# A change to a kernel

A Trainium2 kernel in Tile. Each change is traced through the code before it is run; then its result is given, and at the end why.

## The kernel

This version passes the check below. Lines that stand in the diff are not repeated here, as marked.

~~~python
from contextlib import ExitStack
from itertools import chain
import concourse.bass as bass
import concourse.tile as tile
from concourse import mybir
from concourse._compat import with_exitstack
# ... lines 7 to 12 stand in the diff
PSUM = bass.MemoryType.PSUM
DRAM = bass.MemoryType.DRAM
P = 128
C = 256
KC = C // P
L = 1024
HL = 512
NG = 16
HEADS, DH = 4, 32
INNER = HEADS * DH
NJ = L // P
DI = 512
ND = DI // P
# ... lines 26 to 31 stand in the diff
    ("b_out", KC), ("b_ff2", KC), ("g1", KC), ("beta1", KC), ("g2", KC), ("beta2", KC),
    ("b_ff1", 1), ("conv_b", ND), ("dt_b", ND), ("D", ND),
    ("conv_w", ND * CONV), ("rel_h", KC * 32), ("rel_w", KC * 32), ("A_log", ND * NS),
):
    _COLS[_name] = (_n, _w)
    _n += _w
NV = _n
@with_exitstack
def attention_then_scan_kernel(
    ctx: ExitStack,
    tc: tile.TileContext,
    x: bass.AP,
    pos: bass.AP,
    w_qk: bass.AP,
    w_v: bass.AP,
    w_out: bass.AP,
    w_ff1: bass.AP,
    w_ff2: bass.AP,
    w_gate: bass.AP,
    w_in: bass.AP,
    w_x: bass.AP,
    w_dt: bass.AP,
    w_o: bass.AP,
    gate_bias: bass.AP,
    vecs: bass.AP,
    out: bass.AP,
):
    nc = tc.nc
    B = x.shape[0]
# ... lines 61 to 121 stand in the diff
        return wide.tile([P, L + 2 + CONV], F32, name=name, tag="wide")[:, :n]
    def hwork(name):
# ... lines 124 to 211 stand in the diff
                    nc.tensor.matmul(
# ... lines 213 to 223 stand in the diff
                    nc.tensor.matmul(
# ... lines 225 to 258 stand in the diff
                        i = hf * (NJ // 2) + c
# ... lines 260 to 342 stand in the diff
                for k in range(KC):
                    nc.tensor.matmul(
# ... lines 345 to 367 stand in the diff
                for d in range(ND):
                    nc.tensor.matmul(
# ... lines 370 to 496 stand in the diff
    import numpy as np
    import concourse.bacc as bacc
    from concourse.bass_utils import run_bass_kernel_spmd
    a0 = {k[8:]: np.asarray(v) for k, v in inputs.items() if k.startswith("L0_conv_")}
    a1 = {k[8:]: np.asarray(v) for k, v in inputs.items() if k.startswith("L1_conv_")}
    x = np.asarray(inputs["x"])
    B = x.shape[0]
    def by_part(v, k):
        return v.reshape(k, P, -1).transpose(1, 0, 2).reshape(P, -1)
    qkv = a0["w_qkv"].reshape(C, 3, HEADS, DH)
    parts = {
        "b_out": by_part(a0["b_out"], KC), "b_ff2": by_part(a0["b_ff2"], KC),
        "g1": by_part(a0["g1"], KC), "beta1": by_part(a0["beta1"], KC),
        "g2": by_part(a0["g2"], KC), "beta2": by_part(a0["beta2"], KC),
        "b_ff1": by_part(a0["b_ff1"], 1),
        "conv_b": by_part(a1["conv_b"], ND), "dt_b": by_part(a1["dt_proj_b"], ND),
        "D": by_part(a1["D"], ND), "conv_w": by_part(a1["conv_w"], ND),
        "rel_h": by_part(a1["rel_h"], KC), "rel_w": by_part(a1["rel_w"], KC),
        "A_log": by_part(a1["A_log"], ND),
    }
    arrays = {
        "x": x.reshape(B, C, L),
        "pos": a0["pos_embedding"][0].T,
        "w_qk": qkv[:, :2].transpose(0, 2, 1, 3).reshape(C, 2 * INNER),
        "w_v": qkv[:, 2].reshape(C, INNER),
        "w_out": a0["w_out"],
        "w_ff1": a0["w_ff1"],
        "w_ff2": a0["w_ff2"],
        "w_gate": a1["gate_w"].transpose(1, 2, 0),
        "w_in": a1["in_proj_w"].T,
        "w_x": a1["x_proj_w"].T,
        "w_dt": a1["dt_proj_w"].T,
        "w_o": a1["out_proj_w"].T,
        "gate_bias": a1["gate_b"][None],
        "vecs": np.concatenate([parts[n] for n in _COLS], axis=1),
    }
    arrays = {f"in_{k}_dram": np.ascontiguousarray(v) for k, v in arrays.items()}
    nc = bacc.Bacc("TRN2", target_bir_lowering=False, num_devices=1)
    args = [
        nc.dram_tensor(k, v.shape, mybir.dt.from_np(v.dtype), kind="ExternalInput").ap()
        for k, v in arrays.items()
    ]
    args.append(nc.dram_tensor("out_0_dram", (B, C, L), F32, kind="ExternalOutput").ap())
    with tile.TileContext(nc) as tc:
        attention_then_scan_kernel(tc, *args)
    r = run_bass_kernel_spmd(nc, [arrays], core_ids=[0])
    return r.results[0]["out_0_dram"].reshape(x.shape)
~~~

## The check

Each version is built for the chip and then run in the instruction-level simulator with its race detector on. The run must end, and the outputs must be finite and agree with the reference within bounds. A version can fail by a data race, a semaphore race, a deadlock, NaN or inf, wrong values, a read of memory that it has not written, or a refusal by the build. The simulator fills memory that was never written with NaN and refuses most reads of bytes that still belong to an earlier tile. Tile gives a tile its slot at its first write; tiles of one tag take their slots in the order in which the code first writes them, while other ready work may be reordered; a deadlock over slots is found when the kernel is built.

## Change 1, to the kernel above

~~~diff
--- before.py
+++ after.py
@@ -7,6 +7,7 @@
 from concourse.bass import ds, ts
 from concourse.masks import make_identity
 F32 = mybir.dt.float32
+BF16 = mybir.dt.bfloat16
 AF = mybir.ActivationFunctionType
 ALU = mybir.AluOpType
 AX = mybir.AxisListType
@@ -26,6 +27,10 @@
 NS = 64
 RANK = 16
 CONV = 4
+TB = 256
+NT = L // TB
+SLOTS = 32
+UNITS = ND * NT * 2 * 8
 _COLS = {}
 _n = 0
 for _name, _w in (
@@ -61,61 +66,21 @@
     def pool(name, bufs, **kw):
         return ctx.enter_context(tc.tile_pool(name=name, bufs=bufs, **kw))
     const = pool("const", 1)
-    xres = pool("xres", 2)
-    xpads = pool("xpads", 2)
-    wide = pool("wide", 10)
-    upool = pool("upool", 2 * ND)
-    dtp = pool("dtp", 1)
-    dels = pool("dels", 2)
+    wts = pool("wts", 1)
+    wide = pool("wide", 8)
     half = pool("half", 4)
-    ptp = pool("ptp", 3)
+    pcp = pool("pcp", 2)
+    ptp = pool("ptp", 4)
     small = pool("small", 2)
-    scan = pool("scan", 2)
-    bcd = pool("bcd", 2, space=DRAM)
-    mm = pool("mm", 3, space=PSUM)
+    dutp = pool("dutp", 5)
+    blk = pool("blk", 2)
+    hst = pool("hst", 1)
+    dram = pool("dram", 2, space=DRAM)
+    dram1 = pool("dram1", 1, space=DRAM)
+    aps = pool("aps", 4, space=PSUM)
+    yps = pool("yps", 1, space=PSUM)
     accp = pool("accp", 1, space=PSUM)
-    yps = pool("yps", 1, space=PSUM)
-    vec = const.tile([P, NV], F32, name="vec")
-    nc.sync.dma_start(vec, vecs)
-    def col(name, i=0, n=1):
-        o, w = _COLS[name]
-        assert i + n <= w
-        return vec[:, o + i : o + i + n]
-    def weight(name, src, k):
-        t = const.tile([P, k, src.shape[-1]], F32, name=name)
-        nc.sync.dma_start(t, src.rearrange("(k p) e -> p k e", p=P))
-        return t
-    wqk_s = weight("wqk_s", w_qk, KC)
-    wv_s = weight("wv_s", w_v, KC)
-    wout_s = weight("wout_s", w_out, 1)
-    wff1_s = weight("wff1_s", w_ff1, KC)
-    wff2_s = weight("wff2_s", w_ff2, 1)
-    win_s = weight("win_s", w_in, KC)
-    wx_s = weight("wx_s", w_x, ND)
-    wo_s = weight("wo_s", w_o, ND)
-    wg_s = const.tile([P, KC, 3, C], F32, name="wg_s")
-    nc.sync.dma_start(wg_s, w_gate.rearrange("(k p) t o -> p k t o", p=P))
-    wdt_s = const.tile([RANK, DI], F32, name="wdt_s")
-    nc.sync.dma_start(wdt_s, w_dt)
-    gate_b = const.tile([P, HL], F32, name="gate_b")
-    for q in range(2):
-        nc.sync.dma_start(gate_b[:, ts(q, C)], gate_bias.partition_broadcast(P))
-    ident = const.tile([P, P], F32, name="ident")
-    make_identity(nc, ident)
-    fold = const.tile([P, 2, P], F32, name="fold")
-    nc.vector.memset(fold, 0.0)
-    for i in range(2):
-        for j in range(2):
-            nc.vector.tensor_copy(
-                fold[ts(j, 64), i, ts(i, 64)], ident[ts(j, 64), ts(j, 64)]
-            )
-    avg = const.tile([P, P], F32, name="avg")
-    nc.vector.memset(avg, 1.0 / C)
-    eps = const.tile([P, 1], F32, name="eps")
-    nc.vector.memset(eps, 1e-5)
-    a_neg = const.tile([P, ND * NS], F32, name="a_neg")
-    nc.scalar.activation(a_neg, col("A_log", 0, ND * NS), AF.Exp)
-    nc.vector.tensor_scalar(a_neg, a_neg, -1.0, None, ALU.mult)
+    mm = pool("mm", 2, space=PSUM)
     def psum(name, dims=P):
         return mm.tile([P, HL], F32, name=name, tag="mm")[:dims]
     def work(name, n=L):
@@ -124,88 +89,183 @@
         return half.tile([P, HL], F32, name=name, tag="half")
     def hs(h):
         return ts(h, HL)
+    vec = const.tile([P, NV], F32, name="vec")
+    nc.sync.dma_start(vec, vecs)
+    def col(name, i=0, n=1):
+        o, w = _COLS[name]
+        assert i + n <= w
+        return vec[:, o + i : o + i + n]
+    gate_b = const.tile([P, HL], F32, name="gate_b")
+    for q in range(2):
+        nc.sync.dma_start(gate_b[:, ts(q, C)], gate_bias.partition_broadcast(P))
+    ident = const.tile([P, P], F32, name="ident")
+    make_identity(nc, ident)
+    avg = const.tile([P, P], F32, name="avg")
+    nc.vector.memset(avg, 1.0 / C)
+    eps = const.tile([P, 1], F32, name="eps")
+    nc.vector.memset(eps, 1e-5)
+    cwh = const.tile([P, ND * CONV], F32, name="cwh")
+    nc.vector.tensor_scalar(cwh, col("conv_w", 0, ND * CONV), 0.5, None, ALU.mult)
+    cbh = const.tile([P, ND], F32, name="cbh")
+    nc.vector.tensor_scalar(cbh, col("conv_b", 0, ND), 0.5, None, ALU.mult)
+    a_neg = work("a_neg", ND * NS)
+    nc.scalar.activation(a_neg, col("A_log", 0, ND * NS), AF.Exp)
+    nc.vector.tensor_scalar(a_neg, a_neg, -1.0, None, ALU.mult)
+    acol = const.tile([P, DI // 2], F32, name="acol")
+    for k in range(ND):
+        ps = psum("acol_ps")
+        for j in range(2):
+            nc.tensor.matmul(
+                ps[ts(j, NS), :64], a_neg[:, ts(k, NS)], ident[:, j:P:2], start=True, stop=True
+            )
+        nc.scalar.copy(acol[:, ts(k, 64)], ps[:, :64])
+    pick = const.tile([96, 16, 2, NS], BF16, name="pick")
+    for p in range(3):
+        r = ts(p, 32)
+        v = ident[r, r].rearrange("p (i j) -> p i j", j=2)
+        nc.vector.tensor_copy(pick[r], v.unsqueeze(3).to_broadcast([32, 16, 2, NS]))
+    par = const.tile([P, 2], F32, name="par")
+    turn = const.tile([P, 32], F32, name="turn")
+    grid = ident.rearrange("p (g r) -> p g r", g=4)
+    for j in range(2):
+        nc.vector.tensor_reduce(par[:, j : j + 1], grid[:, :, j:16:2], AX.XY, ALU.add)
+    nc.vector.tensor_tensor(
+        turn.rearrange("p (g c) -> p g c", g=4), grid[:, :, 0:16:2], grid[:, :, 1:16:2], ALU.add
+    )
+    cd = const.tile([P, TB // 8, P], F32, name="cd")
+    nc.vector.memset(cd, 0.0)
+    yb = yps.tile([P, HL], F32, name="yb")
+    nc.vector.memset(yb, 0.0)
+    hbuf = [hst.tile([P, SLOTS, TB], F32, name=f"h{h}", tag=f"h{h}") for h in range(2)]
+    rel = dram1.tile([C, L], F32, name="rel", tag="rel")
+    for k in range(KC):
+        t = work("rel_s").rearrange("p (i j) -> p i j", j=32)
+        rh = col("rel_h", 32 * k, 32).unsqueeze(1).to_broadcast([P, 32, 32])
+        rw = col("rel_w", 32 * k, 32).unsqueeze(2).to_broadcast([P, 32, 32])
+        nc.vector.tensor_copy(t, rh)
+        nc.vector.tensor_tensor(t, t, rw, ALU.add)
+        nc.sync.dma_start(rel[ts(k, P), :], t)
+    def weights(*specs):
+        w = wts.tile([P, 4672], F32, name="w", tag="w")
+        at, views = 0, []
+        for src, k in specs:
+            n = src.shape[-1]
+            if k == 0:
+                v = w[: src.shape[0], at : at + n]
+                nc.sync.dma_start(v, src)
+                at += n
+            else:
+                v = w[:, at : at + k * n].rearrange("p (k e) -> p k e", k=k)
+                nc.sync.dma_start(v, src.rearrange("(k p) e -> p k e", p=P))
+                at += k * n
+            views.append(v)
+        return views
     def grouped(ap):
         return ap.rearrange("p (h g t) -> p h g t", g=NG, t=2)
     def over_group(s):
         return s.unsqueeze(1).unsqueeze(3).to_broadcast([P, L // (2 * NG), NG, 2])
     def group_norm(src, dst):
-        def mean_of(parts, name):
-            s = small.tile([P, KC, NG], F32, name=f"{name}_s", tag=f"{name}_s")
-            for k in range(KC):
-                view = parts[k].rearrange("p (h g t) -> p g h t", g=NG, t=2)
-                nc.vector.tensor_reduce(s[:, k, :], view, AX.XY, ALU.add)
+        def sum_of(part, s, k):
+            view = part.rearrange("p (h g t) -> p g h t", g=NG, t=2)
+            nc.vector.tensor_reduce(s[:, k, :], view, AX.XY, ALU.add)
+        def mean_of(s, name):
             m = psum(f"{name}_ps")[:, :NG]
             for k in range(KC):
                 nc.tensor.matmul(m, avg, s[:, k, :], start=(k == 0), stop=(k == KC - 1))
             return m
         per = C / (C * L / NG)
-        m = mean_of(src, "gn_m")
-        mean = small.tile([P, NG], F32, name="gn_mean", tag="gn_mean")
-        nc.vector.tensor_scalar(mean, m, per, None, ALU.mult)
-        yield
-        sq = []
+        s = small.tile([P, KC, NG], F32, name="gn_s", tag="gn_s")
         for k in range(KC):
-            nc.vector.tensor_tensor(
-                grouped(dst[k]), grouped(src[k]), over_group(mean), ALU.subtract
-            )
+            sum_of(src[k], s, k)
+            yield
+        m = mean_of(s, "gn_m")
+        yield
+        nc.vector.tensor_scalar(m, m, per, None, ALU.mult)
+        s = small.tile([P, KC, NG], F32, name="gn_q", tag="gn_s")
+        for k in range(KC):
+            nc.vector.tensor_tensor(grouped(dst[k]), grouped(src[k]), over_group(m), ALU.subtract)
+            yield
             q = work("gn_sq")
             nc.scalar.activation(q, dst[k], AF.Square)
-            sq.append(q)
-            yield
-        v = mean_of(sq, "gn_v")
-        rstd = small.tile([P, NG], F32, name="gn_rstd", tag="gn_rstd")
-        nc.scalar.activation(rstd, v, AF.Ln, bias=eps, scale=per)
-        nc.scalar.activation(rstd, rstd, AF.Exp, scale=-0.5)
+            yield
+            sum_of(q, s, k)
+            yield
+        v = mean_of(s, "gn_v")
+        yield
+        nc.scalar.activation(v, v, AF.Ln, bias=eps, scale=per)
+        nc.scalar.activation(v, v, AF.Exp, scale=-0.5)
         yield
         for k in range(KC):
-            nc.vector.tensor_tensor(
-                grouped(dst[k]), grouped(dst[k]), over_group(rstd), ALU.mult
-            )
+            nc.vector.tensor_tensor(grouped(dst[k]), grouped(dst[k]), over_group(v), ALU.mult)
             yield
     def layer_norm(src, dst, g, b):
+        vs = []
         for h in range(2):
             m = psum("ln_m")
             for k in range(KC):
                 nc.tensor.matmul(m, avg, src[k][:, hs(h)], start=(k == 0), stop=(k == KC - 1))
-            v = psum("ln_v")
+            yield
+            qs = []
             for k in range(KC):
                 d = dst[k][:, hs(h)]
                 nc.vector.tensor_tensor(d, src[k][:, hs(h)], m, ALU.subtract)
+            yield
+            for k in range(KC):
                 q = hwork("ln_sq")
-                nc.scalar.activation(q, d, AF.Square)
-                nc.tensor.matmul(v, avg, q, start=(k == 0), stop=(k == KC - 1))
-            r = hwork("ln_r")
-            nc.scalar.activation(r, v, AF.Ln, bias=eps)
-            nc.scalar.activation(r, r, AF.Exp, scale=-0.5)
-            yield
+                nc.scalar.activation(q, dst[k][:, hs(h)], AF.Square)
+                qs.append(q)
+            yield
+            v = psum("ln_v")
+            for k in range(KC):
+                nc.tensor.matmul(v, avg, qs[k], start=(k == 0), stop=(k == KC - 1))
+            vs.append(v)
+            yield
+        for v in vs:
+            nc.scalar.activation(v, v, AF.Ln, bias=eps)
+        for v in vs:
+            nc.scalar.activation(v, v, AF.Exp, scale=-0.5)
+        yield
+        for h in range(2):
             for k in range(KC):
                 d = dst[k][:, hs(h)]
-                nc.vector.scalar_tensor_tensor(d, d, col(g, k), r, ALU.mult, ALU.mult)
-                nc.vector.tensor_scalar(d, d, col(b, k), None, ALU.add)
+                nc.vector.tensor_tensor(d, d, vs[h], ALU.mult)
+            yield
+        for h in range(2):
+            for k in range(KC):
+                d = dst[k][:, hs(h)]
+                nc.scalar.activation(d, d, AF.Identity, bias=col(b, k), scale=col(g, k))
             yield
     state = [dict() for _ in range(B)]
+    def load_x(b, src):
+        xs = []
+        for k in range(KC):
+            t = work("xs")
+            nc.sync.dma_start(t, src[ts(k, P), :])
+            xs.append(t)
+        return xs
+    def store(dst, tiles):
+        for k, t in enumerate(tiles):
+            nc.sync.dma_start(dst[ts(k, P), :], t)
     def attention_layer(b):
-        X = xres.tile([P, KC, L], F32, name="X", tag="X")
-        state[b]["X"] = X
-        nc.gpsimd.dma_start(X, x[b].rearrange("(k p) l -> p k l", p=P))
-        tok = []
-        for k in range(KC):
-            t = work("tok")
-            nc.gpsimd.dma_start(t, pos[ts(k, P), :])
-            tok.append(t)
-        yield
-        xs = [X[:, k, :] for k in range(KC)]
+        wqk_s, wv_s, wout_s, wff1_s, wff2_s = weights(
+            (w_qk, KC), (w_v, KC), (w_out, 1), (w_ff1, KC), (w_ff2, 1)
+        )
+        xs = load_x(b, x[b])
+        tok = load_x(b, pos)
+        yield
         gn = [work("gn") for _ in range(KC)]
         yield from group_norm(xs, gn)
         for k in range(KC):
             nc.vector.tensor_tensor(tok[k], tok[k], gn[k], ALU.add)
-        yield
+            yield
+        kept = dram.tile([C, L], F32, name="kept", tag="kept")
+        store(kept, tok)
         xn = [work("xn") for _ in range(KC)]
         yield from layer_norm(tok, xn, "g1", "beta1")
         vv = []
         for g in range(2):
             t = work("vv").rearrange("p (j h e) -> p j h e", j=NJ // 2, h=HEADS)
-            nc.gpsimd.memset(t[:, :, :, DH:], 1.0)
+            nc.vector.memset(t[:, :, :, DH:], 1.0)
             ps = psum("v_ps").rearrange("p (j e) -> p j e", j=NJ // 2)
             for j in range(NJ // 2):
                 for k in range(KC):
@@ -213,11 +273,13 @@
                         ps[:, j, :], xn[k][:, ts(g * (NJ // 2) + j, P)], wv_s[:, k, :],
                         start=(k == 0), stop=(k == KC - 1),
                     )
+            yield
             nc.scalar.copy(t[:, :, :, :DH], ps.rearrange("p j (h d) -> p j h d", h=HEADS))
             vv.append(t)
-            yield
         def query_key(pair):
             qa, ka = work("qa"), work("ka")
+            for e in range(2):
+                nc.vector.memset(ka[2 * DH * e + DH : 2 * DH * e + DH + 1], 1.0)
             for hf in range(2):
                 ps = psum("qk_ps")
                 for k in range(KC):
@@ -225,34 +287,40 @@
                         ps, wqk_s[:, k, ts(pair, P)], xn[k][:, hs(hf)],
                         start=(k == 0), stop=(k == KC - 1),
                     )
+                yield
                 for e in range(2):
                     o = 2 * DH * e
                     nc.scalar.activation(
                         qa[o : o + DH, hs(hf)], ps[o : o + DH], AF.Copy, scale=DH**-0.5
                     )
                     nc.scalar.copy(ka[o : o + DH, hs(hf)], ps[o + DH : o + 2 * DH])
-            for e in range(2):
-                nc.gpsimd.memset(ka[2 * DH * e + DH : 2 * DH * e + DH + 1], 1.0)
+            yield
             return qa, ka
         ao = sums = None
         for pair in range(HEADS // 2):
-            qa, ka = query_key(pair)
-            yield
+            qa, ka = yield from query_key(pair)
             mx = small.tile([P, 2, NJ, 2], F32, name="mx", tag="mx")
+            waiting = []
+            def maxima():
+                for s, e, c, hf in waiting:
+                    nc.vector.tensor_reduce(mx[:, e, c, hf : hf + 1], s, AX.X, ALU.max)
+                waiting.clear()
             for c in range(NJ):
                 for hf in range(2):
+                    maxima()
                     for e in range(2):
                         r = ds(2 * DH * e, DH)
                         s = psum("s_ps")
-                        nc.tensor.matmul(
-                            s, qa[r, ts(c, P)], ka[r, hs(hf)], start=True, stop=True
-                        )
-                        nc.vector.tensor_reduce(mx[:, e, c, hf : hf + 1], s, AX.X, ALU.max)
+                        nc.tensor.matmul(s, qa[r, ts(c, P)], ka[r, hs(hf)], start=True, stop=True)
+                        waiting.append((s, e, c, hf))
                     yield
+            maxima()
             neg = small.tile([P, 2, NJ], F32, name="neg", tag="neg")
             nc.vector.tensor_reduce(neg, mx, AX.X, ALU.max, negate=True)
+            yield
             for e in range(2):
                 o = 2 * DH * e + DH
+                rows = []
                 for hf in range(2):
                     row = psum("row_ps", 1)
                     for c in range(NJ // 2):
@@ -260,83 +328,154 @@
                         nc.tensor.matmul(
                             row[:, ts(c, P)], neg[:, e, i : i + 1], ident, start=True, stop=True
                         )
-                    nc.scalar.copy(qa[o : o + 1, hs(hf)], row)
-            yield
+                    rows.append(row)
+                yield
+                for hf in range(2):
+                    nc.scalar.copy(qa[o : o + 1, hs(hf)], rows[hf])
+                yield
             if pair == 0:
                 ao, sums = work("ao"), work("sums")
             for hf in range(2):
                 av = accp.tile([P, HL], F32, name="av", tag="av")
-                for j in range(NJ):
-                    pts = []
-                    for e in range(2):
-                        r = ds(2 * DH * e, DH + 1)
-                        s = psum("st_ps")
-                        nc.tensor.matmul(
-                            s, ka[r, ts(j, P)], qa[r, hs(hf)], start=True, stop=True
-                        )
-                        pt = ptp.tile([P, HL], F32, name="pt", tag="pt")
-                        nc.scalar.activation(pt, s, AF.Exp)
-                        pts.append(pt)
+                pts = []
+                def values(j):
                     for e in range(2):
                         nc.tensor.matmul(
                             av[ts(e, 2 * DH)],
                             vv[j // (NJ // 2)][:, j % (NJ // 2), 2 * pair + e, :], pts[e],
                             start=(j == 0), stop=(j == NJ - 1),
                         )
+                    pts.clear()
+                for j in range(NJ):
+                    if pts:
+                        values(j - 1)
+                    for e in range(2):
+                        r = ds(2 * DH * e, DH + 1)
+                        s = psum("st_ps")
+                        nc.tensor.matmul(s, ka[r, ts(j, P)], qa[r, hs(hf)], start=True, stop=True)
+                        pt = ptp.tile([P, HL], F32, name="pt", tag="pt")
+                        nc.scalar.activation(pt, s, AF.Exp)
+                        pts.append(pt)
                     yield
+                values(NJ - 1)
+                yield
                 for e in range(2):
                     h, o = 2 * pair + e, 2 * DH * e
                     nc.scalar.copy(ao[ts(h, DH), hs(hf)], av[o : o + DH])
                     nc.scalar.copy(sums[ts(h, DH), hs(hf)], av[o + DH : o + 2 * DH])
-            yield
+                yield
+        tok = load_x(b, kept)
         for hf in range(2):
             nc.vector.reciprocal(sums[:, hs(hf)], sums[:, hs(hf)])
+            yield
             nc.vector.tensor_tensor(ao[:, hs(hf)], ao[:, hs(hf)], sums[:, hs(hf)], ALU.mult)
+            yield
+        for hf in range(2):
+            outs = []
             for k in range(KC):
                 ps = psum("o_ps")
                 nc.tensor.matmul(ps, wout_s[:, 0, ts(k, P)], ao[:, hs(hf)], start=True, stop=True)
+                outs.append(ps)
+            yield
+            for k in range(KC):
                 t = tok[k][:, hs(hf)]
-                nc.vector.scalar_tensor_tensor(t, ps, col("b_out", k), t, ALU.add, ALU.add)
-            yield
+                nc.vector.scalar_tensor_tensor(t, outs[k], col("b_out", k), t, ALU.add, ALU.add)
+            yield
+        xs = load_x(b, x[b])
         xn = [work("xn2") for _ in range(KC)]
         yield from layer_norm(tok, xn, "g2", "beta2")
         for k in range(KC):
-            nc.gpsimd.tensor_tensor(xs[k], xs[k], tok[k], ALU.add)
+            nc.vector.tensor_tensor(xs[k], xs[k], tok[k], ALU.add)
+            yield
         hdn = work("hdn")
+        f1 = []
         for hf in range(2):
             ps = psum("f1_ps")
             for k in range(KC):
                 nc.tensor.matmul(
                     ps, wff1_s[:, k, :], xn[k][:, hs(hf)], start=(k == 0), stop=(k == KC - 1)
                 )
-            nc.scalar.activation(hdn[:, hs(hf)], ps, AF.Gelu, bias=col("b_ff1"))
+            f1.append(ps)
+            yield
         for hf in range(2):
+            nc.scalar.activation(hdn[:, hs(hf)], f1[hf], AF.Gelu, bias=col("b_ff1"))
+        yield
+        for hf in range(2):
+            outs = []
             for k in range(KC):
                 ps = psum("f2_ps")
                 nc.tensor.matmul(ps, wff2_s[:, 0, ts(k, P)], hdn[:, hs(hf)], start=True, stop=True)
+                outs.append(ps)
+            yield
+            for k in range(KC):
                 t = xs[k][:, hs(hf)]
-                nc.vector.scalar_tensor_tensor(t, ps, col("b_ff2", k), t, ALU.add, ALU.add)
-            yield
+                nc.vector.scalar_tensor_tensor(t, outs[k], col("b_ff2", k), t, ALU.add, ALU.add)
+            yield
+        state[b]["xs"] = xs
+        xr = dram.tile([C, L], F32, name="xr", tag="xr")
+        state[b]["xr"] = xr
+        store(xr, xs)
     def scan_inputs(b):
-        X = state[b]["X"]
-        xp = xpads.tile([P, KC, L + 2], F32, name="xp", tag="xp")
-        state[b]["xp"] = xp
-        nc.gpsimd.memset(xp[:, :, 0:1], 0.0)
-        nc.gpsimd.memset(xp[:, :, L + 1 : L + 2], 0.0)
-        body = [xp[:, k, 1 : L + 1] for k in range(KC)]
-        yield from group_norm([X[:, k, :] for k in range(KC)], body)
+        st = state[b]
+        wx_s, win_s, wdt_s, wg_s = weights(
+            (w_x, ND), (w_in, KC), (w_dt, 0), (w_gate.rearrange("c t o -> c (t o)"), KC)
+        )
+        wg_s = wg_s.rearrange("p k (t o) -> p k t o", t=3)
+        xs = st.pop("xs")
+        xp = [work("xp", L + 2) for _ in range(KC)]
+        body = [t[:, 1 : L + 1] for t in xp]
+        for t in xp:
+            nc.vector.memset(t[:, 0:1], 0.0)
+            nc.vector.memset(t[:, L + 1 : L + 2], 0.0)
+        yield from group_norm(xs, body)
+        del xs
+        rels = load_x(b, rel)
+        yield
+        yield
         for k in range(KC):
-            v = body[k].rearrange("p (i j) -> p i j", j=32)
-            rh = col("rel_h", 32 * k, 32).unsqueeze(1).to_broadcast([P, 32, 32])
-            rw = col("rel_w", 32 * k, 32).unsqueeze(2).to_broadcast([P, 32, 32])
-            nc.vector.tensor_tensor(v, v, rh, ALU.add)
-            nc.vector.tensor_tensor(v, v, rw, ALU.add)
-            yield
+            nc.vector.tensor_tensor(body[k], body[k], rels[k], ALU.add)
+            yield
+        del rels
+        zs = dram.tile([DI, L], F32, name="zs", tag="zs")
+        for d in range(ND):
+            z = work("z")
+            for hf in range(2):
+                ps = psum("z_ps")
+                for k in range(KC):
+                    nc.tensor.matmul(
+                        ps, win_s[:, k, ds(DI + d * P, P)], body[k][:, hs(hf)],
+                        start=(k == 0), stop=(k == KC - 1),
+                    )
+                yield
+                t = hwork("z_t")
+                nc.scalar.activation(t, ps, AF.Tanh, scale=0.5)
+                yield
+                nc.vector.scalar_tensor_tensor(z[:, hs(hf)], t, 1.0, ps, ALU.add, ALU.mult)
+            nc.sync.dma_start(zs[ts(d, P), :], z)
+        gs = dram.tile([C, L], F32, name="gs", tag="gs")
+        for o in range(KC):
+            g = work("g")
+            for hf in range(2):
+                ps = psum("g_ps")
+                for q in range(2):
+                    first = o * HL + hf * 2 + q
+                    for i in range(3 * KC):
+                        k, t = divmod(i, 3)
+                        nc.tensor.matmul(
+                            ps[:, ts(q, C)], xp[k][:, ds(first + t, P, 4)], wg_s[:, k, t, :],
+                            start=(i == 0), stop=(i == 3 * KC - 1),
+                        )
+                    yield
+                nc.vector.tensor_tensor(ps, ps, gate_b, ALU.add)
+                yield
+                nc.scalar.activation(g[:, hs(hf)], ps, AF.Tanh, scale=0.5)
+            nc.sync.dma_start(gs[ts(o, P), :], g)
         us = []
+        ud = dram.tile([DI, L], F32, name="ud", tag="ud")
         for d in range(ND):
             up = work("up", L + CONV - 1)
-            nc.gpsimd.memset(up[:, : CONV - 1], 0.0)
-            u = upool.tile([P, L], F32, name="u", tag="u")
+            nc.vector.memset(up[:, : CONV - 1], 0.0)
+            u = work("u")
             last = d * CONV + CONV - 1
             for hf in range(2):
                 ps = psum("u_ps")
@@ -345,23 +484,27 @@
                         ps, win_s[:, k, ts(d, P)], body[k][:, hs(hf)],
                         start=(k == 0), stop=(k == KC - 1),
                     )
+                yield
                 nc.scalar.copy(up[:, ds(CONV - 1 + hf * HL, HL)], ps)
                 nc.scalar.activation(
                     u[:, hs(hf)], ps, AF.Identity,
-                    bias=col("conv_b", d), scale=col("conv_w", last),
+                    bias=cbh[:, d : d + 1], scale=cwh[:, last : last + 1],
                 )
-            yield
+                yield
             for t in range(CONV - 1):
+                i = d * CONV + t
                 nc.vector.scalar_tensor_tensor(
-                    u, up[:, t : t + L], col("conv_w", d * CONV + t), u, ALU.mult, ALU.add
+                    u, up[:, t : t + L], cwh[:, i : i + 1], u, ALU.mult, ALU.add
                 )
+                yield
+            nc.scalar.activation(up[:, :L], u, AF.Tanh)
+            yield
+            nc.vector.scalar_tensor_tensor(u, up[:, :L], 1.0, u, ALU.add, ALU.mult)
             us.append(u)
             yield
-        for u in us:
-            nc.scalar.activation(u, u, AF.Silu)
-        yield
-        dt = dtp.tile([RANK, L], F32, name="dt", tag="dt")
-        bc = work("bc")
+            nc.sync.dma_start(ud[ts(d, P), :], u)
+        del xp, body
+        dt, bc = work("dt"), work("bc")
         for hf in range(2):
             for dst, lo, n in ((dt, 0, RANK), (bc, RANK, 2 * NS)):
                 ps = psum("x_ps", n)
@@ -370,127 +513,259 @@
                         ps, wx_s[:, d, lo : lo + n], us[d][:, hs(hf)],
                         start=(d == 0), stop=(d == ND - 1),
                     )
-                nc.scalar.copy(dst[:, hs(hf)], ps)
-            yield
-        rows = bcd.tile([2 * NS, L], F32, name="rows", tag="rows")
-        nc.gpsimd.dma_start(rows, bc)
-        state[b].update(us=us, dt=dt, rows=rows)
-        yield
-    def deltas(b, d):
-        delta = dels.tile([P, L], F32, name="delta", tag="delta", bufs=1)
-        for hf in range(2):
-            ps = psum("d_ps")
-            nc.tensor.matmul(
-                ps, wdt_s[:, ts(d, P)], state[b]["dt"][:, hs(hf)], start=True, stop=True
-            )
-            o = delta[:, hs(hf)]
-            e, s, l = hwork("sp_e"), hwork("sp_s"), hwork("sp_l")
-            nc.scalar.activation(e, ps, AF.Abs, bias=col("dt_b", d))
-            nc.scalar.activation(e, e, AF.Exp, scale=-1.0)
-            nc.vector.tensor_scalar(s, e, 1.0, None, ALU.add)
-            nc.scalar.activation(l, s, AF.Ln)
-            nc.vector.scalar_tensor_tensor(e, s, 1.0, e, ALU.subtract, ALU.subtract)
-            nc.vector.tensor_tensor(l, l, e, ALU.subtract)
-            nc.scalar.activation(o, ps, AF.Relu, bias=col("dt_b", d))
-            nc.vector.tensor_tensor(o, o, l, ALU.add)
-        du = dels.tile([P, L], F32, name="du", tag="du", bufs=1)
-        nc.vector.tensor_tensor(du, delta, state[b]["us"][d], ALU.mult)
-        return delta, du
-    def scan_layer(b, side):
-        us, rows = state[b]["us"], state[b]["rows"]
+                yield
+                nc.scalar.copy(dst[:n, hs(hf)], ps)
+        rows = dram.tile([2 * NS, L], F32, name="rows", tag="rows")
+        yield
+        nc.sync.dma_start(rows, bc)
+        dps = dram.tile([ND * 3 * P, L], BF16, name="dps", tag="dps")
+        dus = dram.tile([ND * NT * P, TB], F32, name="dus", tag="dus")
+        dpv = dps.rearrange("(k p q) t -> k q p t", p=3, q=P)
+        duv = dus.rearrange("(k t h m r) c -> k h r m t c", k=ND, t=NT, h=2, r=4)
         for d in range(ND):
-            delta, du = deltas(b, d)
-            y4 = [yps.tile([P, 2, HL], F32, name="y", tag=f"y{i}") for i in range(2)]
-            hhs = []
-            for n in range(NS):
-                bt = scan.tile([P, L], F32, name="bt", tag="bt")
-                ct = scan.tile([P, L], F32, name="ct", tag="ct")
-                nc.sync.dma_start(bt, rows[n : n + 1].partition_broadcast(P))
-                nc.sync.dma_start(ct, rows[NS + n : NS + n + 1].partition_broadcast(P))
-                da = scan.tile([P, L], F32, name="da", tag="da")
-                at = d * NS + n
-                nc.scalar.activation(da, delta, AF.Exp, scale=a_neg[:, at : at + 1])
-                hh = scan.tile([P, L], F32, name="hh", tag="hh", bufs=4)
-                nc.vector.tensor_tensor(hh, du, bt, ALU.mult)
-                nc.vector.tensor_tensor_scan(hh, da, hh, 0.0, ALU.mult, ALU.add)
-                nc.vector.tensor_tensor(hh, hh, ct, ALU.mult)
-                hhs.append(hh)
-                if n % 2 == 0:
-                    continue
-                for hf in range(2):
-                    for j in range(2):
-                        for i in range(2):
-                            nc.tensor.matmul(
-                                y4[i][ts(j, 64), hf, :], ident[ts(i, 64), ts(i, 64)],
-                                hhs[j][ts(i, 64), hs(hf)],
-                                start=(n == 1), stop=(n == NS - 1),
-                            )
-                hhs = []
-                next(side, None)
+            delta = work("delta")
+            pss = []
             for hf in range(2):
-                y = psum("y_ps")
-                for i in range(2):
-                    t = hwork("yq")
-                    nc.scalar.copy(t, y4[i][:, hf, :])
-                    nc.tensor.matmul(y, fold[:, i, :], t, start=(i == 0), stop=(i == 1))
-                u = us[d][:, hs(hf)]
-                nc.vector.scalar_tensor_tensor(u, u, col("D", d), y, ALU.mult, ALU.add)
+                ps = psum("d_ps")
+                nc.tensor.matmul(ps, wdt_s[:, ts(d, P)], dt[:RANK, hs(hf)], start=True, stop=True)
+                pss.append(ps)
+            yield
+            es = [hwork("sp_e") for _ in range(2)]
+            for e, ps in zip(es, pss):
+                nc.scalar.activation(e, ps, AF.Abs, bias=col("dt_b", d))
+                nc.scalar.activation(e, e, AF.Exp, scale=-1.0)
+                nc.scalar.activation(ps, ps, AF.Relu, bias=col("dt_b", d))
+            yield
+            ss = [hwork("sp_s") for _ in range(2)]
+            for s, e in zip(ss, es):
+                nc.vector.tensor_scalar(s, e, 1.0, None, ALU.add)
+                nc.vector.scalar_tensor_tensor(e, s, 1.0, e, ALU.subtract, ALU.subtract)
+            yield
+            for s in ss:
+                nc.scalar.activation(s, s, AF.Ln)
+            yield
             for hf in range(2):
-                ps = psum("z_ps")
-                for k in range(KC):
-                    nc.tensor.matmul(
-                        ps, win_s[:, k, ds(DI + d * P, P)],
-                        state[b]["xp"][:, k, ds(1 + hf * HL, HL)],
-                        start=(k == 0), stop=(k == KC - 1),
+                nc.vector.tensor_tensor(ss[hf], ss[hf], es[hf], ALU.subtract)
+                nc.vector.tensor_tensor(delta[:, hs(hf)], ss[hf], pss[hf], ALU.add)
+                yield
+            del es, ss, pss
+            du = work("du")
+            nc.vector.tensor_tensor(du, delta, us[d], ALU.mult)
+            yield
+            for hh in range(2):
+                for r in range(4):
+                    at = 64 * hh + 16 * r
+                    nc.sync.dma_start(
+                        duv[d, hh, r], du[at : at + 16].rearrange("m (t c) -> m t c", t=NT)
                     )
-                z = hwork("z")
-                nc.scalar.activation(z, ps, AF.Silu)
-                u = us[d][:, hs(hf)]
-                nc.vector.tensor_tensor(u, u, z, ALU.mult)
+            for hf in range(2):
+                pc = pcp.tile([P, 3, HL], BF16, name="pc", tag="pc")
+                o = delta[:, hs(hf)]
+                nc.scalar.copy(pc[:, 0, :], o)
+                yield
+                nc.vector.tensor_tensor(o, o, pc[:, 0, :], ALU.subtract)
+                yield
+                nc.scalar.copy(pc[:, 1, :], o)
+                yield
+                nc.vector.tensor_tensor(pc[:, 2, :], o, pc[:, 1, :], ALU.subtract)
+                yield
+                nc.sync.dma_start(dpv[d][:, :, hs(hf)], pc)
+        st.update(zs=zs, gs=gs, ud=ud, rows=rows, dps=dps, dus=dus)
+        st["ys"] = dram.tile([DI, L], F32, name="ys", tag="ys")
+        yield
     def gate_and_store(b):
         st = state[b]
+        (wo_s,) = weights((w_o, ND))
+        ys = []
+        for d in range(ND):
+            t = work("y")
+            nc.sync.dma_start(t, st["ys"][ts(d, P), :])
+            ys.append(t)
+        gs, xs = load_x(b, st["gs"]), load_x(b, st["xr"])
+        yield
+        yield
         for o in range(KC):
             for hf in range(2):
-                ps = psum("g_ps")
-                for q in range(2):
-                    first = o * HL + hf * 2 + q
-                    for i in range(3 * KC):
-                        k, t = divmod(i, 3)
-                        nc.tensor.matmul(
-                            ps[:, ts(q, C)], st["xp"][:, k, ds(first + t, P, 4)], wg_s[:, k, t, :],
-                            start=(i == 0), stop=(i == 3 * KC - 1),
-                        )
-                g = hwork("g")
-                nc.vector.tensor_tensor(g, ps, gate_b, ALU.add)
-                nc.scalar.activation(g, g, AF.Sigmoid)
                 ps = psum("m_ps")
                 for q in range(2):
                     first = o * HL + hf * 2 + q
                     for d in range(ND):
                         nc.tensor.matmul(
-                            ps[:, ts(q, C)], st["us"][d][:, ds(first, P, 4)], wo_s[:, d, :],
+                            ps[:, ts(q, C)], ys[d][:, ds(first, P, 4)], wo_s[:, d, :],
                             start=(d == 0), stop=(d == ND - 1),
                         )
-                nc.vector.tensor_tensor(g, g, ps, ALU.mult)
-                t = st["X"][:, o, hs(hf)]
-                nc.gpsimd.tensor_tensor(t, t, g, ALU.add)
-                yield
-            nc.gpsimd.dma_start(out[b, ts(o, P), :], st["X"][:, o, :])
+                    yield
+                g = gs[o][:, hs(hf)]
+                nc.vector.scalar_tensor_tensor(g, g, 1.0, ps, ALU.add, ALU.mult)
+                t = xs[o][:, hs(hf)]
+                nc.vector.scalar_tensor_tensor(t, g, 0.25, t, ALU.mult, ALU.add)
+                yield
+            nc.sync.dma_start(out[b, ts(o, P), :], xs[o])
         st.clear()
+    units = [
+        (b, k, t, h, i)
+        for b in range(B) for k in range(ND) for t in range(NT) for h in range(2) for i in range(8)
+    ]
+    blocks, loaded, decays = {}, {}, {}
+    def load(n):
+        b, k, t, h, i = units[n]
+        st = state[b]
+        if (h, i) == (0, 0):
+            pieces = blk.tile([96, ND, TB], BF16, name="pieces", tag="pieces")
+            for p in range(3):
+                nc.sync.dma_start(
+                    pieces[ts(p, 32)],
+                    st["dps"][ds((3 * k + p) * P, P), ts(t, TB)].rearrange("(r q) t -> q r t", q=32),
+                )
+            bt = blk.tile([P, TB], F32, name="bt", tag="bt")
+            ct = blk.tile([P, TB], F32, name="ct", tag="ct")
+            for j in range(2):
+                nc.sync.dma_start(bt[ts(j, NS)], st["rows"][:NS, ts(t, TB)])
+                nc.sync.dma_start(ct[ts(j, NS)], st["rows"][NS:, ts(t, TB)])
+            blocks[b, k, t] = {"pieces": pieces, "bt": bt, "ct": ct}
+        if (h, i) == (1, 4):
+            u = blk.tile([P, TB], F32, name="u_y", tag="u_y")
+            z = blk.tile([P, TB], F32, name="z_y", tag="z_y")
+            nc.sync.dma_start(u, st["ud"][ts(k, P), ts(t, TB)])
+            nc.sync.dma_start(z, st["zs"][ts(k, P), ts(t, TB)])
+            blocks[b, k, t].update(u=u, z=z)
+        du = dutp.tile([P, 4, TB], F32, name="dub", tag="dub")
+        src = st["dus"].rearrange(
+            "(k t h i j r) c -> k t h i j (r c)", k=ND, t=NT, h=2, i=8, j=2
+        )[k, t, h, i]
+        for j in range(2):
+            nc.sync.dma_start(
+                du[ts(j, NS)].rearrange("p r c -> p (r c)"), src[j : j + 1].partition_broadcast(NS)
+            )
+        loaded[n] = du
+    def inputs(n):
+        b, k, t, h, i = units[n]
+        bt = blocks[b, k, t]["bt"].unsqueeze(1).to_broadcast([P, 2, TB])
+        for r in range(2):
+            v = loaded[n][:, ts(r, 2), :]
+            nc.gpsimd.tensor_tensor(v, v, bt, ALU.mult)
+    def decay(n):
+        b, k, t, h, i = units[n]
+        pieces = blocks[b, k, t]["pieces"]
+        decays[n] = []
+        for r in range(2):
+            a = aps.tile([P, 2, TB], F32, name="a", tag="a")
+            for e in range(2):
+                w = pick[:, 8 * e + i].rearrange("p j n -> p (j n)")
+                nc.tensor.matmul(a[:, e, :], w, pieces[:, 2 * h + r, :], start=True, stop=True)
+            decays[n].append(a)
+        for r in range(2):
+            for e in range(2):
+                q = 64 * k + 32 * h + 16 * r + 8 * e + i
+                a = decays[n][r][:, e, :]
+                nc.scalar.activation(a, a, AF.Exp, scale=acol[:, q : q + 1])
+    def scan(n):
+        b, k, t, h, i = units[n]
+        for r in range(2):
+            for e in range(2):
+                s = 16 * r + 8 * e + i
+                hh = hbuf[h][:, s, :]
+                first = hbuf[h][:, s, TB - 1 : TB] if t else 0.0
+                nc.vector.tensor_tensor_scan(
+                    hh, decays[n][r][:, e, :], loaded[n][:, 2 * r + e, :], first, ALU.mult, ALU.add
+                )
+        del decays[n], loaded[n]
+    def spread_c(b, k, t):
+        ct = blocks[b, k, t]["ct"].rearrange("p (a c) -> p a c", c=8)
+        for j in range(2):
+            nc.scalar.copy(cd[ts(j, NS), :, j : j + 127 : 18], ct[ts(j, NS)])
+    def outputs(b, k, t, h):
+        def sums(s):
+            for c in range(8):
+                for g in range(4):
+                    at = 32 * s + 8 * g + c
+                    nc.tensor.matmul(
+                        yb[32 * g : 32 * g + 16, ts(s, SLOTS)],
+                        cd[:, at // 8, ts(at % 8, 16)], hbuf[h][:, :, at],
+                        start=(c == 0), stop=(c == 7),
+                    )
+        for s in range(5):
+            sums(s)
+            yield
+        sums(5)
+        sums(6)
+        yield
+        sums(7)
+        y2 = blk.tile([P, 2 * TB], F32, name="y2", tag="y2")
+        for j in range(2):
+            nc.scalar.activation(
+                y2[:, j : 2 * TB : 2], yb[:, :TB], AF.Identity, scale=par[:, j : j + 1]
+            )
+        yield
+        own = ts(h, 64)
+        for s in range(8):
+            nc.tensor.matmul(
+                yb[own, ds(TB + 32 * s, 32)], y2[:, ts(s, 64)], turn, start=True, stop=True
+            )
+        yield
+        u, z = blocks[b, k, t]["u"], blocks[b, k, t]["z"]
+        nc.vector.scalar_tensor_tensor(
+            u[own], u[own], col("D", k)[own], yb[own, TB:], ALU.mult, ALU.add
+        )
+        if h == 1:
+            nc.vector.tensor_tensor(u, u, z, ALU.mult)
+            nc.sync.dma_start(state[b]["ys"][ts(k, P), ts(t, TB)], u)
+            del blocks[b, k, t]
     def prepare(b):
         return chain(attention_layer(b), scan_inputs(b))
-    for _ in prepare(0):
+    def pause(n):
+        for _ in range(n):
+            yield
+    steps = sum(1 for _ in prepare(0))
+    AHEAD = 4
+    for n in range(AHEAD):
+        load(n)
+    for n in range(2):
+        inputs(n)
+        decay(n)
+    running = []
+    side, left = iter(()), 0.0
+    for n, (b, k, t, h, i) in enumerate(units):
+        at = n % UNITS
+        if at == 0:
+            parts, total = [], 0
+            if b > 0:
+                parts.append(gate_and_store(b - 1))
+                total += 14
+            if b + 1 < B:
+                parts.append(prepare(b + 1))
+                total += steps
+            side = chain(*parts)
+            rate, due = total / (UNITS - 22), 0.0
+        if n + AHEAD < len(units):
+            if at == UNITS - AHEAD:
+                for _ in side:
+                    pass
+            load(n + AHEAD)
+        if n + 2 < len(units):
+            inputs(n + 2)
+        for g in list(running):
+            if next(g, g) is g:
+                running.remove(g)
+        if i == 0 and n > 0:
+            g = outputs(*units[n - 1][:4])
+            next(g)
+            running.append(g)
+        if (h, i) == (0, 7):
+            spread_c(b, k, t)
+        if at >= 12:
+            due += rate
+            while due >= 1.0:
+                next(side, None)
+                due -= 1.0
+        scan(n)
+        if n + 2 < len(units):
+            decay(n + 2)
+    for g in running:
+        for _ in g:
+            pass
+    for _ in outputs(*units[-1][:4]):
         pass
-    for b in range(B):
-        parts = []
-        if b > 0:
-            parts.append(gate_and_store(b - 1))
-        if b + 1 < B:
-            parts.append(prepare(b + 1))
-        side = chain(*parts)
-        scan_layer(b, side)
-        for _ in side:
-            pass
     for _ in gate_and_store(B - 1):
         pass
 def kernel(**inputs):
~~~

### Trace

1. Hunks in order.
   - Constants: `BF16`, `TB`=256, `NT`=4, `SLOTS`=32, `UNITS`=4*4*2*8=256.
   - Pools: `wide` 10 to 8; new `wts`, `pcp`, `dutp`, `blk`, `hst`, `dram`, `dram1`; PSUM becomes `aps` 4, `yps` 1, `accp` 1, `mm` 2.
   - Tables: `acol`, `pick`, `par`, `turn`, `cd`, persistent `yb` and `hbuf`, DRAM `rel`; weights are reloaded into one tag `w`.
   - Norms and attention: more yields, statistics kept in PSUM, `tok` and `xs` spilled or reloaded.
   - `scan_inputs`: z, gate, u, rows, delta pieces and du go to DRAM.
   - `gate_and_store`: reloads four y, two gs and two xs tiles.
   - Scan: 256 units per batch, generator `outputs`, side work paced by `rate`. The old per-batch `for _ in side: pass` is removed.

2. Space. PSUM: `a` is 2*256*4 = 2048 bytes, one bank; 4+1+1+2 = 8 banks, exactly full. SBUF per partition, roughly: const 26.6 KB with `cd`, `w` 18688, wide 8*4120, half 8192, pcp 6144, ptp 8192, dutp 20480, blk 16384, hst 65536, small under 1 KB. The total is near 204000 bytes against about 212,800, so it fits. `w` needs 576+2048+512+1536 = 4672 columns for the scan weights, exactly its width.

3. Do eight `wide` slots suffice? In attention, pair 0 holds xn 2, vv 2, qa, ka, ao, sums = 8. Pair 1 takes over the qa/ka slots after their last reads. In `scan_inputs`, us 4 + xp 2 + up peaks at 7. Later us 4, dt, bc, delta, du make 8. The gate holds 4+2+2 = 8, after the previous `prepare` is exhausted. No ninth live tile appears.

4. Do two `mm` banks suffice? `maxima()` reads the two old `s_ps` before two new ones are written. In layer norm, `vs[0]` stays while m of h=1 is read, and only then is `vs[1]` written. rows, outs, f1 and pss are two each. This holds.

5. Slots of the unit pipeline. At unit n, `load(n+4)` makes five `dub` tiles live, n to n+4, and `dutp` has 5. `decay(n+2)` follows `scan(n)`, so `a` tiles number 4 of 4. `u_y` of a block is requested at its unit 8; the preceding block's copy sits in the other slot and finishes in that same iteration. No cycle here.

6. Decay indices. `pick[32p+q, i, j, n]` = ident[q, 2i+j]. With column 8e+i it selects q = 16e+2i+j, and `pieces[:, 2h+r]` gives channel 64h+32r+16e+2i+j. `acol` at q=64k+32h+16r+8e+i with partition half j is that same channel. The du store row is 64h+4m+r', the load takes m=2i+j, and the scan reads r'=2r+e: the same channel again. The two matmuls in one `a` bank each start and stop, so the flag clearing described in the Trainium skill's PSUM page loses no sum.

7. Outputs. `cd[64j+n, at//8, 16c+2c+j]` holds C; slices 0:127:18 and 1:128:18 give eight columns each. A matmul group accumulates over c in quadrant g, so the four open groups lie in four quadrants of the `yb` bank, which the PSUM page calls independent. Rows 16 to 31 of each quadrant stay zero from the memset. `y2` at 64s+2slot+j times `turn` gives time 32s+8g+c. The generator's steps fall at i=0..7, and its last part runs before the next `outputs` begins. `spread_c` at (0,7) follows `sums(7)` of the old block, traced at i=6. The order is sound.

8. Does `scan` overwrite `hbuf[h]` too soon? The same h is rescanned eight units later, while its sums end at i=6. The carry `hbuf[h][:, s, TB-1]` is the previous t's last value at that slot, and t=0 uses 0.0. In the arithmetic, half-scaled conv gives silu as v(1+tanh v); z and the gate carry a factor 2 each, removed by 0.25. All consistent.

9. Do the loads see their stores? For batch b+1, `load` first runs at at=252 of batch b. There `if at == UNITS - AHEAD: for _ in side: pass` empties `side` first, so `dps`, `dus` and `rows` are issued. `gate_and_store(b-1)` starts at at≥12, after the last `outputs` of b-1 ended at at=8. Good.

10. What finishes `side` in the last batch? That drain is nested in `if n + AHEAD < len(units)`. In batch B-1 at at=252, n+4 equals len(units), so the drain is skipped. If B≥2, `side` is `gate_and_store(B-2)` with `total` = 14. Only the pacing advances it.

11. Count the pacing. rate = 14/(256-22) = 14/234 = 0.0598. Iterations with at≥12 run from 12 to 255, 244 of them. The accumulated due is 244*14/234 = 14.6, so `next(side, None)` is called 14 times.

12. Count the generator's yields. Two come after the loads; each (o, hf) has one per q, that is two, plus one after the last update: 3*4 = 12. Total 14. The first call reaches yield 1 and the fourteenth reaches yield 14, the one after o=1, hf=1. Behind it stand `nc.sync.dma_start(out[b, ts(o, P), :], xs[o])` for o=1 and `st.clear()`. A fifteenth call would be needed.

13. Does anything later make that call? After the unit loop come `for g in running`, `outputs(*units[-1][:4])` and `gate_and_store(B - 1)`. None touches `side`. The store for o=0 happened on the call that passed yield 8, but `out[B-2, 128:256]` is never written. B is not printed; two-batch overlap is what the structure is built for. With B=1 the branch would vanish.

14. Remaining places. GpSimd touches only SBUF (`loaded`, `bt`). Vector scans take one PSUM input. SBUF inputs of `u[own]` and `col("D", k)[own]` start together. Transfers use HWDGE without casts; `pc` and `dps` are both bf16. Nothing else fails.

15. Weighing: slots, banks and indices close. The one certain fault, for B≥2 on every schedule, is the missing final store of the last-but-one batch's second channel half. Nothing in the kernel reads those bytes, so no on-chip read is refused. The output array keeps its never-written fill, NaN in the simulator, so the forecast is a non-finite output. The doubt is B and how an untouched output is filled.

Verdict before the run: it produces NaN or inf (chance of passing: 14 in 100).

### Result

The version produced NaN or inf.

~~~text
output 0 (16, 256, 32, 32): relative error nan (under 2e-2 is asked for); farthest at (14, 128, 0, 0): nan for -2.4657113552093506; 131072 of 4194304 elements are not finite
~~~

## Trying a fix

Steps 10 to 13 found this fault. With B = 16, `out[B-2, 128:256]` is batch 14 from channel 128, where the message has its farthest element, and 128 * 1024 is its 131072 non-finite elements. A repair must exhaust `side` after the last unit, before `gate_and_store(B - 1)` takes slots.

~~~diff
--- before.py
+++ after.py
@@ -767,4 +767,6 @@
     for _ in outputs(*units[-1][:4]):
         pass
+    for _ in side:
+        pass
     for _ in gate_and_store(B - 1):
         pass
~~~

The added loop makes the fifteenth call, which issues the store of `xs[1]` for batch 14 and clears its state; with B of 1 it would find an empty chain. It allocates no tile and precedes the last `gate_and_store`, so slot order stays as before. All other elements were already finite. The remaining risk is a wrong value that the NaN in the relative error hid, which the index checks of the trace make unlikely. Chance of passing: 95 in 100.

The patched version passed the check.

The patched version passed, so the missing store was the only fault the check saw; it was not run on a chip. The patch cures the fault by adding the one missing call. The first cause's "must exhaust `side` after the last unit" is too strong: `total += 15` would give 244*15/234 = 15.6, thus 15 calls, the last at `at` = 245, or one unit later if the floating-point sum falls just short, and in either case inside the unit loop. That variant is not tested here.

## Why change 1 failed

A Python generator issues what stands behind its last yield only when `next` is called on it once more than the number of times it yields. That follows from the language, not from the chip. Before the change, `for _ in side: pass` after each `scan_layer` supplied that call in every batch, the last included, whatever the pacing had reached.

By the code, a chip would be harmed too: the program contains no store for this half, so the output would keep whatever the memory held (not run). The check's rule that unwritten memory is NaN merely makes it visible.

The trace in hindsight. The forecast was right. Steps 10 to 12 decided it, and they hold: the skipped drain, the 14 calls against 14 yields, and the store behind the last yield. Step 13 placed the missing half correctly. The doubts left in step 15, the value of B and how an untouched output is filled, are settled: 16 batches, and NaN.

To carry over. When side work is a paced Python generator, count the calls of `next` needed to run past its last yield, one more than the number of times it yields. Where work stands behind that yield, check that in every batch, the last included, either the pacing makes that many calls or a drain is reached that makes the rest.
